# A change to a kernel

A Trainium2 kernel in raw Bass. Each change is traced through the code before it is run; then its result is given, and at the end why.

## The inputs

The reference program's inputs, by name, type and shape:

~~~text
x: float32 [8, 256, 128]
ctx_1024: float32 [8, 256, 128]
mask_BxS2_ik0: int32 [8, 256]
mask_BxSxS2_fk1: float32 [8, 256, 256]
L0_attn_Wq: float32 [128, 128]
L0_attn_Wk: float32 [128, 128]
L0_attn_Wv: float32 [128, 128]
L0_attn_Wo: float32 [128, 128]
L0_xattn_Wq: float32 [128, 128]
L0_xattn_bq: float32 [128]
L0_xattn_Wk: float32 [128, 128]
L0_xattn_bk: float32 [128]
L0_xattn_Wv: float32 [128, 128]
L0_xattn_bv: float32 [128]
L0_xattn_Wo: float32 [128, 128]
L0_xattn_bo: float32 [128]
L0_ffn_w_gate: float32 [512, 128]
L0_ffn_w_up: float32 [512, 128]
L0_ffn_w_down: float32 [128, 512]
L1_attn_norm_w: float32 [4, 128]
L1_attn_norm_b: float32 [4, 128]
L1_attn_in_proj_w: float32 [4, 128, 512]
L1_attn_conv_w: float32 [4, 256, 4]
L1_attn_conv_b: float32 [4, 256]
L1_attn_xproj_w: float32 [4, 256, 96]
L1_attn_dtproj_w: float32 [4, 64, 256]
L1_attn_dtproj_b: float32 [4, 256]
L1_attn_A_log: float32 [4, 256, 16]
L1_attn_skip_D: float32 [4, 256]
L1_attn_out_proj_w: float32 [4, 256, 128]
L1_attn_fn_w: float32 [128]
L1_attn_fn_b: float32 [128]
L1_xattn_w_q: float32 [16, 128, 64]
L1_xattn_w_k: float32 [16, 128, 64]
L1_xattn_w_v: float32 [16, 128, 64]
L1_xattn_w_o: float32 [16, 64, 128]
L1_ffn_router_w: float32 [8, 128]
L1_ffn_router_b: float32 [8]
L1_ffn_expert_w: float32 [8, 128, 128]
L1_ffn_expert_b: float32 [8, 128]
~~~

## The kernel

This version passes the check below. Parts that the changes do not touch are left out, as marked.

~~~python
from contextlib import ExitStack
import concourse.bass as bass
from concourse import mybir
ALU = mybir.AluOpType
ACT = mybir.ActivationFunctionType
AX = mybir.AxisListType
F32 = mybir.dt.float32
BF16 = mybir.dt.bfloat16
I32 = mybir.dt.int32
ds = bass.ds
P = 128
B = 8
L = 256
T = B * L
NT = T // P
CH = 512
HALF = 1024
NH = 16
# ... lines 19 to 26 left out
NE = 8
class Chip:
# ... lines 29 to 32 left out
        self.made = []
    def sb(self, name, shape, dt=F32):
        return self.ctx.enter_context(self.nc.sbuf_tensor(name, shape, dt))
    def psb(self, bank):
        return self.ps[:, bank, :].bitcast(BF16)
class Stage:
    def __init__(self, chip, name):
        self.nc, self.name, self.ctx = chip.nc, name, ExitStack()
        self.whole, self.made = chip.whole, chip.made
# ... lines 42 to 46 left out
    def sb(self, name, shape, dt=F32):
        return self.ctx.enter_context(self.nc.sbuf_tensor(f"{self.name}_{name}", shape, dt))
    def sem(self, name):
        made = self.whole.enter_context(self.nc.semaphore(f"{self.name}_{name}"))
        self.made.append(made)
        return made
def constants(c):
# ... lines 54 to 61 left out
    with Stage(c, "const") as s:
        made = s.sem("made")
        with nc.Block() as block:
            @block.gpsimd
            def _(pool):
# ... lines 67 to 73 left out
                pool.affine_select(out=c.ident[:, :], in_=c.ident[:, :], compare_op=ALU.not_equal, fill=1.0,
                                   base=0, pattern=[[-1, P]], channel_multiplier=1).then_inc(made, 1)
                pool.affine_select(out=c.centre[:, :], in_=c.centre[:, :], compare_op=ALU.not_equal,
                                   fill=1.0 - 1.0 / P, base=0, pattern=[[-1, P]],
                                   channel_multiplier=1).then_inc(made, 1)
# ... lines 79 to 81 left out
def load_stage(c, g):
    nc = c.nc
    with Stage(c, "load") as s:
# ... lines 85 to 112 left out
        banks = [jobs[i:i + 4] for i in range(0, len(jobs), 4)]
        with nc.Block() as block:
# ... lines 115 to 121 left out
            def _(act):
# ... lines 123 to 129 left out
                for n in range(1, 8, 2):
                    act.wait_ge(turned, n + 1)
                    dst = c.cT if n < 4 else c.xT
                    act.activation(dst[:, (n % 4) * CH:(n % 4 + 1) * CH], c.ps[:, n % 4, :], ACT.Copy).then_inc(copied_act, 1)
# ... lines 134 to 139 left out
                for h in range(4):
                    act.wait_ge(lnv_done, h + 1)
                    act.activation(rstd[:, h * CH:(h + 1) * CH], lnv[:, h * CH:(h + 1) * CH], ACT.Exp,
                                   scale=-0.5).then_inc(rstd_done, 1)
# ... lines 144 to 188 left out
            def _(dve):
                for n in range(0, 8, 2):
                    dve.wait_ge(turned, n + 1)
                    dst = c.cT if n < 4 else c.xT
                    dve.tensor_copy(dst[:, (n % 4) * CH:(n % 4 + 1) * CH], c.ps[:, n % 4, :]).then_inc(copied_dve, 1)
                dve.wait_ge(mask_read, 16)
                dve.tensor_scalar(c.maskrow[:, :, :], mi[:, :, :], 0.0, MASKED, ALU.is_equal, ALU.mult).then_inc(mask_done, 1)
                dve.wait_ge(mask_done, 1)
                dve.tensor_reduce(c.present[:, :], c.maskrow[:, :, :], AX.X, ALU.max).then_inc(mask_done, 1)
# ... lines 198 to 200 left out
                dve.reciprocal(absent[:, :], c.present[:, :]).then_inc(mask_done, 1)
                dve.wait_ge(mask_done, 4)
                dve.tensor_tensor(c.present[:, :], c.present[:, :], absent[:, :], ALU.mult).then_inc(mask_done, 1)
                dve.wait_ge(weights_in, 16 * 13)
                for k, src in enumerate((wg[:, 0:4, :], wg[:, 4:8, :], wd[:, :])):
                    dve.tensor_reduce(part[:, k:k + 1], src, AX.XY if k < 2 else AX.X, ALU.add,
                                      apply_absolute_value=True).then_inc(sums, 1)
                for h in range(4):
                    dve.wait_ge(rstd_done, h + 1)
                    dve.tensor_tensor(c.xn[:, h * CH:(h + 1) * CH], c.ps[:, 4 + h, :], rstd[:, h * CH:(h + 1) * CH],
                                      ALU.mult).then_inc(normed, 1)
                for n in (8, 9):
                    a = n - 8
                    dve.wait_ge(turned, n + 1)
                    dve.tensor_copy(c.wqk[:, 2 * a:2 * a + 2, :], c.ps[:, n % 4, 0:2 * P]
                                    .rearrange("p (a d) -> p a d", a=2)).then_inc(step, 1)
                    dve.tensor_copy(c.wvo[:, 2 * a:2 * a + 2, :], c.ps[:, n % 4, 2 * P:4 * P]
# ... lines 218 to 225 left out
                dve.tensor_scalar(c.wmean[:, :], c.ps[:, 4, 0:3], 1.0 / (F * P), 1e-5, ALU.mult, ALU.max).then_inc(step, 1)
                dve.wait_ge(step, 3)
                dve.reciprocal(wscale[:, :], c.wmean[:, :]).then_inc(step, 1)
                dve.wait_ge(step, 4)
                for k, src in enumerate((wg[:, 0:4, :], wg[:, 4:8, :], wd[:, :])):
# ... lines 231 to 233 left out
                    dve.tensor_scalar(w, src, wscale[:, k:k + 1], ROUND, ALU.mult, ALU.add).then_inc(step, 1)
# ... lines 235 to 237 left out
                for k, dst in enumerate((wgq[:, 0:4, :], wgq[:, 4:8, :], wdq[:, :])):
# ... lines 239 to 241 left out
                    dve.tensor_scalar(dst, w, -1.0, None, ALU.max).then_inc(ternary, 1)
# ... lines 243 to 246 left out
                dve.tensor_scalar(c.bqk[:, 0:1], c.bqk[:, 0:1], 8.0 ** -0.5, None, ALU.mult).then_inc(qcopied, 1)
class Norm:
    def __init__(self, c, sq, lnv, rstd):
        self.c, self.sq, self.lnv, self.rstd = c, sq, lnv, rstd
        self.base = 4 * c.norms
        c.norms += 1
    def on_tensor(self, pe):
        c, base = self.c, self.base
        centred, squared, var_done, _, _, _, done = c.norm_sems
        for h in range(4):
            pe.matmul(c.ps[:, h, :], c.centre[:, :], c.xT[:, h * CH:(h + 1) * CH], start=True, stop=True).then_inc(centred, 1)
        for h in range(4):
            pe.wait_ge(squared, base + h + 1)
            pe.matmul(c.ps[:, 4 + h, :], c.average[:, :], self.sq[:, h * CH:(h + 1) * CH],
                      start=True, stop=True).then_inc(var_done, 1)
        pe.wait_ge(done, base + 4)
    def on_scalar(self, act):
        c, base = self.c, self.base
        centred, squared, var_done, lnv_done, rstd_done, _, _ = c.norm_sems
        for h in range(4):
            act.wait_ge(centred, base + h + 1)
            act.activation(self.sq[:, h * CH:(h + 1) * CH], c.ps[:, h, :], ACT.Square).then_inc(squared, 1)
        for h in range(4):
            act.wait_ge(var_done, base + h + 1)
            act.activation(self.lnv[:, h * CH:(h + 1) * CH], c.ps[:, 4 + h, :], ACT.Ln, bias=c.eps[:, 0:1]).then_inc(lnv_done, 1)
        for h in range(4):
            act.wait_ge(lnv_done, base + h + 1)
            act.activation(self.rstd[:, h * CH:(h + 1) * CH], self.lnv[:, h * CH:(h + 1) * CH], ACT.Exp,
                           scale=-0.5).then_inc(rstd_done, 1)
    def on_vector(self, dve):
        c, base = self.c, self.base
        _, _, _, _, rstd_done, _, done = c.norm_sems
        for h in range(4):
            dve.wait_ge(rstd_done, base + h + 1)
            dve.tensor_tensor(c.xn[:, h * CH:(h + 1) * CH], c.ps[:, h, :], self.rstd[:, h * CH:(h + 1) * CH],
                              ALU.mult).then_inc(done, 1)
        dve.wait_ge(done, base + 4)
def norm_stage(c, name, src, dst, gain=None, bias=None, add_to=None, prefetch=None, cleared=()):
    nc = c.nc
    with Stage(c, name) as s:
# ... lines 287 to 289 left out
        centred, squared, var_done, lnv_done, rstd_done, scaled, done = c.norm_sems
        base = 4 * c.norms
        c.norms += 1
        with nc.Block() as block:
            if prefetch:
                @block.sync
                def _(sp):
                    prefetch(sp)
                @block.gpsimd
                def _(pool):
                    for made in cleared:
                        pool.sem_clear(made)
            @block.tensor
            def _(pe):
                for h in range(4):
                    pe.matmul(c.ps[:, h, :], c.centre[:, :], src[:, h * CH:(h + 1) * CH],
                              start=True, stop=True).then_inc(centred, 1)
                for h in range(4):
                    pe.wait_ge(squared, base + h + 1)
                    pe.matmul(c.ps[:, 4 + h, :], c.average[:, :], sq[:, h * CH:(h + 1) * CH],
                              start=True, stop=True).then_inc(var_done, 1)
            @block.scalar
            def _(act):
                for h in range(4):
                    act.wait_ge(centred, base + h + 1)
                    act.activation(sq[:, h * CH:(h + 1) * CH], c.ps[:, h, :], ACT.Square).then_inc(squared, 1)
                for h in range(4):
                    act.wait_ge(var_done, base + h + 1)
                    act.activation(lnv[:, h * CH:(h + 1) * CH], c.ps[:, 4 + h, :], ACT.Ln,
                                   bias=c.eps[:, 0:1]).then_inc(lnv_done, 1)
                for h in range(4):
                    act.wait_ge(lnv_done, base + h + 1)
                    act.activation(rstd[:, h * CH:(h + 1) * CH], lnv[:, h * CH:(h + 1) * CH], ACT.Exp,
                                   scale=-0.5).then_inc(rstd_done, 1)
            @block.vector
            def _(dve):
                for h in range(4):
                    cols = slice(h * CH, (h + 1) * CH)
                    dve.wait_ge(rstd_done, base + h + 1)
                    if add_to is None and gain is None:
                        dve.tensor_tensor(dst[:, cols], c.ps[:, h, :], rstd[:, cols], ALU.mult).then_inc(done, 1)
                        continue
                    dve.tensor_tensor(sq[:, cols], c.ps[:, h, :], rstd[:, cols], ALU.mult).then_inc(scaled, 1)
                    dve.wait_ge(scaled, 2 * h + 1)
                    dve.tensor_scalar(lnv[:, cols], sq[:, cols], gain, bias, ALU.mult, ALU.add).then_inc(scaled, 1)
                    dve.wait_ge(scaled, 2 * h + 2)
                    dve.tensor_tensor(add_to[:, cols], add_to[:, cols], lnv[:, cols], ALU.add).then_inc(done, 1)
# ... lines 337 to 541 stand in the diff
    small = not masked_rows
    W = NH * D
    OG = W // P
    QB = max(1, OG // 2)
    NQK = 2 * QB
    NV = max(1, 2 * W // CH)
    NP = NQK + NV
    GRP = 4 if small else 2
    NG = NH // GRP
    NO = 1 if small else 4
    RP, RT = 8, 8
    LAG = 4
    FIRST_UNIT = NH // 2
    SCALE = float(D) ** -0.5
    O0 = 4
    WO = 5 if small else 7
    wq, wk, wv, wo = weights
    m = None if small else c.mask1
    def head(n):
        return 4 * (n % 4) + n // 4 if small else n
    with Stage(c, name) as s:
        cb = s.sb("cb", [P, L])
        q = s.sb("q", [P, 2, OG, L])
        mx = s.sb("mx", [P, 2, 2])
        den = s.sb("den", [P, RP, 2])
        rec = s.sb("rec", [P, RP, 2])
        pr = s.sb("pr", [P, RP, 2, L])
        pT = s.sb("pT", [P, RT, 2, L])
        oT = s.sb("oT", [P, OG, L])
        sm = s.sb("sm", [P, 2, 2, L])
        if masked_rows:
            k = s.sb("k", [P, 2, NH, L])
            v = s.sb("v", [P, 2, 2, W])
            neg = s.sb("neg", [P, 2, L])
        else:
            k = s.sb("k", [P, 2, L])
            v = s.sb("v", [P, 2, 2, 4, 160])
            mr = s.sb("mr", [P, 2, L])
            km = s.sb("km", [P, 2, NH, L])
            mine = s.sb("mine", [P, NH])
        (consts, ctx_in, proj, evac, neg_done, km_done, scores, s_free, shifted, max_done,
         exp_done, rec_done, pr_done, turned, pT_done, pv, oT_done, out_done, x_done) = (s.sem(n) for n in (
            "consts ctx_in proj evac neg_done km_done scores s_free shifted max_done exp_done "
            "rec_done pr_done turned pT_done pv oT_done out_done x_done").split())
        flat = pr[:, :, :, :].rearrange("p a t k -> p (a t k)")
        norm = Norm(c, flat[:, 0:T], flat[:, T:2 * T], pT[:, 0:RT // 2, :, :].rearrange("p a t q -> p (a t q)"))
        def looped(eng, body):
            body(0, 0, True, True, False)
            body(1, 1, True, False, False)
            with eng.Fori(1, B // 2 - 1) as i:
                body(i * 2, 0, False, False, False)
                body(i * 2 + 1, 1, False, False, False)
            body(B - 2, 0, False, False, False)
            body(B - 1, 1, False, False, True)
# ... lines 596 to 602 left out
        def groups(n, b, p, first):
            done = n - LAG
            if done <= 0:
                if first or done % GRP or done + NH <= 0:
                    return []
                return [((done + NH) // GRP - 1, b - 1, 1 - p, False)]
            return [(done // GRP - 1, b, p, first)] if done % GRP == 0 and done <= NH else []
        with nc.Block() as block:
            @block.gpsimd
            def _(pool):
                if small:
                    pool.memset(v[:, :, :, :], 0.0).then_inc(consts, 1)
                    pool.memset(mine[:, :], 1.0).then_inc(consts, 1)
                    pool.wait_ge(consts, 2)
                    pool.affine_select(out=mine[:, :], in_=mine[:, :], compare_op=ALU.is_ge, fill=0.0, base=0,
                                       pattern=[[-D, NH]], channel_multiplier=1).then_inc(consts, 1)
                    pool.wait_ge(consts, 3)
                    pool.affine_select(out=mine[:, :], in_=mine[:, :], compare_op=ALU.is_ge, fill=0.0, base=D - 1,
                                       pattern=[[D, NH]], channel_multiplier=-1).then_inc(consts, 1)
                else:
                    pool.memset(k[:, :, :], 0.0).then_inc(consts, 1)
                def body(b, p, fresh, first, last):
                    for n in range(NH):
                        pool.wait_ge(rec_done, b * NH + n + 1)
                        r = n % RP
                        pool.tensor_tensor(pr[:, r, :, :], pr[:, r, :, :],
                                           rec[:, r, :].unsqueeze(2).broadcast_to([P, 2, L]), ALU.mult).then_inc(pr_done, 1)
                looped(pool, body)
            @block.tensor
            def _(pe):
# ... lines 633 to 635 left out
                def project(b, n, first, second):
                    bank = c.ps[:, 6 + n % 2, :]
                    if n >= 2:
                        pe.wait_ge(evac, b * NP + n - 1)
                    elif not first:
                        pe.wait_ge(evac, b * NP)
                    if 6 + n == WO and not first and not second:
                        pe.wait_ge(x_done, b - 1)
                    if n < NQK:
                        w, src = (wq, c.xn) if n < QB else (wk, c.cT)
                        for j in range(min(2, OG)):
                            gr = 2 * (n % QB) + j
                            mm = pe.matmul(bank[:, j * L:(j + 1) * L], w[:, gr * P:(gr + 1) * P],
                                           src[:, ds(b * L, L)], start=True, stop=True)
                    else:
                        if n == NQK:
                            pe.wait_ge(ctx_in, b + 1)
                        if small:
                            for t in range(2):
                                mm = pe.matmul(bank[:, t * P:(t + 1) * P], cb[:, t * P:(t + 1) * P], wv,
                                               start=True, stop=True)
                        else:
                            t, half = divmod(n - NQK, 2)
                            mm = pe.matmul(bank, cb[:, t * P:(t + 1) * P], wv[:, half * CH:(half + 1) * CH],
                                           start=True, stop=True)
                    mm.then_inc(proj, 1)
                def score(b, p, n, first):
                    bank = c.ps[:, n % 2, :]
                    if n == 0:
                        pe.wait_ge(evac, b * NP + NQK)
                    if n >= 2 or not first:
                        pe.wait_ge(max_done if small else s_free, b * NH + n - 1)
                    h = head(n)
                    if small:
                        pe.wait_ge(km_done, b * NH + n + 1)
                    for t in range(2):
                        if small:
                            mm = pe.matmul(bank[:, t * L:(t + 1) * L], q[:, p, 0, t * P:(t + 1) * P], km[:, p, h, :],
                                           start=True, stop=True)
                        else:
                            mm = pe.matmul(bank[:, t * L:(t + 1) * L], q[:, p, h // 2, t * P:(t + 1) * P],
                                           k[:, p, h, :], start=True, stop=True)
                    mm.then_inc(scores, 1)
                def turn(b, n, first):
# ... lines 680 to 682 left out
                    for kt in range(2):
                        for t in range(2):
                            mm = pe.transpose(c.ps[:, 2 + n % 2, kt * L + t * P:kt * L + (t + 1) * P],
                                              pr[:, n % RP, t, kt * P:(kt + 1) * P], c.ident[:, :])
                    mm.then_inc(turned, 1)
                def weigh(b, p, g, first):
                    if g == 0:
                        pe.wait_ge(evac, b * NP + NP)
                        if small and not first:
                            pe.wait_ge(oT_done, b)
                    if not small and g % 2 == 0 and (g >= 4 or not first):
                        pe.wait_ge(oT_done, b * NO + g // 2 - 1)
                    pe.wait_ge(pT_done, b * NH + (g + 1) * GRP)
                    for kt in range(2):
                        for n in range(g * GRP, (g + 1) * GRP):
                            h = head(n)
                            if small:
                                i, a = h // 4, h % 4
                                mm = pe.matmul(c.ps[32 * i:32 * i + 32, O0, 0:L], v[:, p, kt, i, 32 * a:32 * a + 32],
                                               pT[:, n % RT, kt, :], start=(g == 0 and kt == 0),
                                               stop=(g == NG - 1 and kt == 1), skip_group_check=True)
                            else:
                                r = h % 2
                                at = (h // 2 % 2) * L
                                mm = pe.matmul(c.ps[64 * r:64 * r + 64, O0 + h // 4 % 2, at:at + L],
                                               v[:, p, kt, h * D:(h + 1) * D], pT[:, n % RT, kt, :],
                                               start=(kt == 0), stop=(kt == 1))
                    mm.then_inc(pv, 1)
                def out_projection(b, fresh, last):
                    pe.wait_ge(oT_done, b * NO)
                    if not fresh:
                        pe.wait_ge(x_done, b - 1)
                    if not small and not last:
                        pe.wait_ge(evac, b * NP + NP)
                    for gr in range(OG):
                        mm = pe.matmul(c.ps[:, WO, 0:L], wo[:, gr * P:(gr + 1) * P], oT[:, gr, :],
                                       start=(gr == 0), stop=(gr == OG - 1))
                    mm.then_inc(out_done, 1)
# ... lines 721 to 727 left out
                def body(b, p, fresh, first, last):
                    for n in range(NH):
                        score(b, p, n, first)
                        if not last:
                            for a in units(n):
                                project(b + 1, a, False, first)
                        if n == LAG + 3 and not first:
                            out_projection(b, fresh, False)
                        step(b, p, n, first)
# ... lines 737 to 740 left out
            def evacuate_turned(eng, b, n, first):
                eng.wait_ge(turned, b * NH + n + 1)
                if n >= RT or not first:
                    eng.wait_ge(pv, b * NG + (n - RT) // GRP + 1)
                src = c.ps[:, 2 + n % 2, :]
                dst = pT[:, n % RT, :, :].rearrange("p t q -> p (t q)")
                if small:
                    eng.tensor_copy(dst, src).then_inc(pT_done, 1)
# ... lines 749 to 751 left out
            def _(act):
                norm.on_scalar(act)
                def evacuate(b, p, n, first, second):
                    act.wait_ge(proj, b * NP + n + 1)
                    bank = c.ps[:, 6 + n % 2, :]
                    if n < NQK:
                        scale = SCALE if n < QB else 1.0
# ... lines 759 to 765 left out
                        else:
# ... lines 767 to 770 left out
                            for r in range(2) if n >= QB else ():
                                row = slice(64 * r, 64 * r + 64)
# ... lines 773 to 798 left out
                def body(b, p, fresh, first, last):
                    for n in range(NH):
                        if not last:
                            for a in units(n):
                                evacuate(b + 1, 1 - p, a, False, first)
                        if small and n + 4 < NH:
                            keys_of_head(b, p, n + 4)
                        elif small and not last:
                            if n + 4 == NH:
                                act.wait_ge(evac, b * NP + NP + NQK)
                            keys_of_head(b + 1, 1 - p, n + 4 - NH)
                        step(b, p, n, first)
                        if n >= RP or not first:
                            act.wait_ge(turned, b * NH + n - RP + 1)
                        act.wait_ge(max_done, b * NH + n + 1)
                        for t in range(2):
                            a = act.activation(pr[:, n % RP, t, :], sm[:, n % 2, t, :], ACT.Exp,
                                               bias=mx[:, n % 2, t:t + 1], scale=-1.0,
                                               accum_out=den[:, n % RP, t:t + 1])
                        a.then_inc(exp_done, 1)
                        if n == 4 and not last:
                            act.wait_ge(proj, b * NP + NP)
                            act.activation(cb[:, :], c.cT[:, ds(b * L + L, L)], ACT.Copy).then_inc(ctx_in, 1)
# ... lines 822 to 825 left out
            def _(dve):
                norm.on_vector(dve)
                def maximum(b, p, n, first):
                    dve.wait_ge(scores, b * NH + n + 1)
                    bank = c.ps[:, n % 2, :].rearrange("p (t k) -> p t k", t=2)
# ... lines 831 to 841 left out
                def invert(b, n, first):
                    dve.wait_ge(exp_done, b * NH + n + 1)
                    if n >= RP or not first:
                        dve.wait_ge(pr_done, b * NH + n - RP + 1)
                    dve.reciprocal(rec[:, n % RP, :], den[:, n % RP, :]).then_inc(rec_done, 1)
# ... lines 847 to 875 left out
                def body(b, p, fresh, first, last):
                    if masked_rows:
                        if not first:
                            dve.wait_ge(max_done, b * NH)
                        dve.tensor_scalar(neg[:, :, :], m[:, ds(b * 2, 2), :], 1.0, 1.0e8,
                                          ALU.subtract, ALU.mult).then_inc(neg_done, 1)
                        dve.wait_ge(neg_done, b + 1)
                    for n in range(NH):
                        maximum(b, p, n, first)
                        step(b, p, n, first)
                        if n == LAG + 4 and not first:
                            finish(b)
# ... lines 888 to 891 left out
def ffn_stage(c):
# ... lines 893 to 895 left out
    with Stage(c, "ffn") as s:
# ... lines 897 to 918 left out
        def looped(eng, step):
            for t in range(FIRST):
                step(t, t % 2, t)
            with eng.Fori(FIRST // 2, LAST // 2) as i:
                for p in range(2):
                    step(i * 2 + p, p, FIRST)
            for t in range(LAST, LAST + 3):
                step(t, t % 2, t)
# ... lines 927 to 1049 left out
def mamba_stage(c, g):
    nc = c.nc
    XB = RANK + 2 * NS
    QUARTERS = 4
# ... lines 1054 to 1070 left out
    with Stage(c, "ma") as s:
# ... lines 1072 to 1079 left out
        A = s.sb("A", [P, 2, 2, GQ, NO])
# ... lines 1081 to 1132 left out
        with nc.Block() as block:
# ... lines 1134 to 1190 left out
            def _(pool):
# ... lines 1192 to 1197 left out
                pool.affine_select(out=fold[:, :], in_=fold[:, :], compare_op=ALU.is_ge, fill=0.0,
                                   base=0, pattern=[[-NI, E32]], channel_multiplier=1).then_inc(consts, 1)
                pool.wait_ge(consts, 4)
                pool.affine_select(out=fold[:, :], in_=fold[:, :], compare_op=ALU.is_ge, fill=0.0,
                                   base=NI - 1, pattern=[[NI, E32]], channel_multiplier=-1).then_inc(consts, 1)
# ... lines 1203 to 1256 left out
            def _(pe):
# ... lines 1258 to 1297 left out
                def out_projection(f):
                    b = (f // QUARTERS) % 2
                    pe.wait_ge(gated, 2 * f + 2)
                    for h in range(2):
                        mm = pe.matmul(c.ps[:, PA, :], w_out[:, b, h, :], z[:, f % 3, h, :], start=(h == 0), stop=(h == 1))
                    mm.then_inc(out_ps, 1)
# ... lines 1304 to 1357 left out
            def _(act):
                def decay(k):
# ... lines 1360 to 1369 left out
                    for a in range(2):
                        no = 2 * np_ + a
                        e = act.activation(c.ps[:, 2 * (k % 2) + a, :], dtR[:, unit(f, h), q, :], ACT.Exp,
                                           scale=A[:, (f // QUARTERS) % 2, h, q, no:no + 1])
# ... lines 1374 to 1515 left out
def expert_stage(c):
    nc = c.nc
    xn = c.xn
    with Stage(c, "moe") as s:
# ... lines 1520 to 1523 left out
        before = s.sb("before", [P, NE, NE])
# ... lines 1525 to 1532 left out
        consts, logits, step, exp_done, picked, turned, pT_done, spread, masked, used, acc = (s.sem(x) for x in (
            "consts", "logits", "step", "exp_done", "picked", "turned", "pT_done", "spread", "masked", "used", "acc"))
        out_done, routed, biased = s.sem("out_done"), s.sem("routed"), s.sem("biased")
        part_1, left, part_2, part_3 = s.sem("part_1"), s.sem("left"), s.sem("part_2"), s.sem("part_3")
        NI = 2 * NE
# ... lines 1538 to 1540 left out
        with nc.Block() as block:
            @block.gpsimd
            def _(pool):
# ... lines 1544 to 1546 left out
                pool.affine_select(out=before[:, :, :], in_=before[:, :, :], compare_op=ALU.is_gt, fill=0.0, base=0,
                                   pattern=[[1, NE], [-1, NE]], channel_multiplier=0).then_inc(consts, 1)
# ... lines 1549 to 1677 left out
def decoder_kernel(nc, g):
    with ExitStack() as ctx:
        c = Chip(nc, ctx)
        c.ps = ctx.enter_context(nc.psum_tensor("ps", [P, 8, CH], F32))
        c.xT = c.sb("xT", [P, T])
        c.cT = c.sb("cT", [P, T])
        c.xn = c.sb("xn", [P, T])
        c.norm_sems = [ctx.enter_context(nc.semaphore(f"norm_{n}")) for n in ("centred", "squared", "var_done", "lnv_done", "rstd_done",
# ... lines 1686 to 1698 left out
            c.wvo = c.sb("wvo", [P, 4, P])
            c.wqk = c.sb("wqk", [P, 4, P])
# ... lines 1701 to 1718 left out
        W = NH * 64
# ... lines 1720 to 1761 left out
~~~

## The check

Each version is built for the chip and then run in the instruction-level simulator with its race detector on. The run must end, and the outputs must be finite and agree with the reference within bounds. A version can fail by a data race, a semaphore race, a deadlock, NaN or inf, wrong values, a read of memory that it has not written, or a refusal by the build. The simulator fills memory that was never written with NaN and refuses most reads of bytes that still belong to an earlier tile.

## Change 1, to the kernel above

~~~diff
--- before.py
+++ after.py
@@ -337,205 +337,244 @@
 def linear_attention_stage(c):
     nc = c.nc
     D = P // NH
-    RS = 8
+    RS = 16
     GRP = 4
     NG = NH // GRP
-    def head(n):
-        return 4 * (n % 4) + n // 4
+    NPAIR = NH // 2
     with Stage(c, "la") as s:
-        xb = s.sb("xb", [P, 2, L])
         low = s.sb("low", [P, 2 * L])
         qk = s.sb("qk", [P, 2, 2, L])
-        qm = s.sb("qm", [P, 2, NH, L])
+        qm = s.sb("qm", [P, 2, 4, L])
         cum = s.sb("cum", [P, L])
         qc = s.sb("qc", [P, L])
         rec = s.sb("rec", [P, 2, L])
         v = s.sb("v", [P, 2, 2, 4, 160])
-        sc = s.sb("sc", [P, RS, 3 * P])
-        tri = s.sb("tri", [P, 3, P])
+        sc = s.sb("sc", [P, RS, 3, P])
+        tri = s.sb("tri", [P, P])
         ones = s.sb("ones", [P, L])
-        mine = s.sb("mine", [P, NH])
+        mine = s.sb("mine", [P, 4, 4])
+        member = s.sb("member", [P, 4])
         group = s.sb("group", [P, NH, D])
         on = s.sb("on", [P, L])
-        (made, x_in, proj, v_proj, low_done, exp_done, feat, cum_done, qc_done, den_done, rec_done, v_done, qm_done,
-         scores, sc_done, pv, scaled, on_done, out_done, x_done) = (s.sem(n) for n in (
-            "made x_in proj v_proj low_done exp_done feat cum_done qc_done den_done rec_done v_done qm_done "
-            "scores sc_done pv scaled on_done out_done x_done").split())
-        def looped(eng, body):
-            body(0, 0, True, True, False)
-            body(1, 1, True, False, False)
-            with eng.Fori(1, B // 2 - 1) as i:
-                body(i * 2, 0, False, False, False)
-                body(i * 2 + 1, 1, False, False, False)
-            body(B - 2, 0, False, False, False)
-            body(B - 1, 1, False, False, True)
+        (made, proj, v_proj, low_done, exp_done, feat, cum_done, qc_done, den_done, rec_done, v_done, qm_done,
+         scores, sc_dve, sc_act, pv, scaled, on_done, out_done, x_done, member_done) = (s.sem(n) for n in (
+            "made proj v_proj low_done exp_done feat cum_done qc_done den_done rec_done v_done qm_done "
+            "scores sc_dve sc_act pv scaled on_done out_done x_done member_done").split())
+        PV, W = 6, 7
+        def tokens(b):
+            return slice(b * L, (b + 1) * L)
+        def banks(j):
+            return slice(2 * (j % 3), 2 * (j % 3) + 2)
+        def slots(j):
+            return slice(2 * (j % NPAIR), 2 * (j % NPAIR) + 2)
         with nc.Block() as block:
             @block.gpsimd
             def _(pool):
-                pool.memset(tri[:, :, :], 1.0).then_inc(made, 1)
+                pool.memset(tri[:, :], 1.0).then_inc(made, 1)
                 pool.memset(v[:, :, :, :, :], 0.0).then_inc(made, 1)
-                pool.memset(mine[:, :], 1.0).then_inc(made, 1)
+                pool.memset(mine[:, :, :], 1.0).then_inc(made, 1)
                 pool.memset(group[:, :, :], 1.0).then_inc(made, 1)
                 pool.memset(ones[:, :], 1.0).then_inc(made, 1)
                 pool.wait_ge(made, 5)
-                for k in (0, 2):
-                    pool.affine_select(out=tri[:, k, :], in_=tri[:, k, :], compare_op=ALU.is_ge, fill=0.0,
-                                       base=0, pattern=[[1, P]], channel_multiplier=-1).then_inc(made, 1)
-                for dst, rest in ((mine[:, :], []), (group[:, :, :], [[0, D]])):
+                pool.affine_select(out=tri[:, :], in_=tri[:, :], compare_op=ALU.is_ge, fill=0.0,
+                                   base=0, pattern=[[1, P]], channel_multiplier=-1).then_inc(made, 1)
+                for dst, pattern in ((mine[:, :, :], [[-D, 4], [-4 * D, 4]]), (group[:, :, :], [[-D, NH], [0, D]])):
                     pool.affine_select(out=dst, in_=dst, compare_op=ALU.is_ge, fill=0.0, base=0,
-                                       pattern=[[-D, NH]] + rest, channel_multiplier=1).then_inc(made, 1)
-                pool.wait_ge(made, 9)
-                for dst, rest in ((mine[:, :], []), (group[:, :, :], [[0, D]])):
+                                       pattern=pattern, channel_multiplier=1).then_inc(made, 1)
+                pool.wait_ge(made, 8)
+                for dst, pattern in ((mine[:, :, :], [[D, 4], [4 * D, 4]]), (group[:, :, :], [[D, NH], [0, D]])):
                     pool.affine_select(out=dst, in_=dst, compare_op=ALU.is_ge, fill=0.0, base=D - 1,
-                                       pattern=[[D, NH]] + rest, channel_multiplier=-1).then_inc(made, 1)
+                                       pattern=pattern, channel_multiplier=-1).then_inc(made, 1)
+                def weighted_q(b):
+                    pool.wait_ge(cum_done, b + 1)
+                    if b >= 1:
+                        pool.wait_ge(den_done, b)
+                    pool.tensor_tensor(qc[:, :], qk[:, b % 2, 0, :], cum[:, :], ALU.mult).then_inc(qc_done, 1)
+                def add_eps(b):
+                    pool.wait_ge(scaled, b + 1)
+                    pool.tensor_scalar(on[:, :], on[:, :], 1e-12, None, ALU.add).then_inc(on_done, 1)
+                weighted_q(0)
+                for b in range(B):
+                    if b >= 1:
+                        add_eps(b - 1)
+                    if b + 1 < B:
+                        weighted_q(b + 1)
+                add_eps(B - 1)
             @block.tensor
             def _(pe):
-                def project(b, p, first):
-                    pe.wait_ge(x_in, b + 1)
-                    if not first:
-                        pe.wait_ge(feat, b)
+                def project(b):
+                    if b >= 1:
                         pe.wait_ge(v_done, b)
+                        pe.wait_ge(rec_done, b)
+                    if b >= 3:
+                        pe.wait_ge(x_done, b - 2)
                     for k in range(2):
-                        mm = pe.matmul(c.ps[:, 6, k * L:(k + 1) * L], c.wqk[:, k, :], xb[:, p, :], start=True, stop=True)
+                        mm = pe.matmul(c.ps[:, W, k * L:(k + 1) * L], c.wqk[:, k, :], c.xn[:, tokens(b)], start=True, stop=True)
                     mm.then_inc(proj, 1)
+                def project_values(b):
+                    pe.wait_ge(feat, b + 1)
                     for t in range(2):
-                        mm = pe.matmul(c.ps[:, 7, t * P:(t + 1) * P], xb[:, p, t * P:(t + 1) * P], c.wvo[:, 0, :],
+                        mm = pe.matmul(c.ps[:, W, t * P:(t + 1) * P], c.xn[:, b * L + t * P:b * L + (t + 1) * P], c.wvo[:, 0, :],
                                        start=True, stop=True)
                     mm.then_inc(v_proj, 1)
-                def denominator(b, first):
+                def denominator(b):
                     pe.wait_ge(qc_done, b + 1)
-                    if not first:
-                        pe.wait_ge(rec_done, b)
-                    pe.matmul(c.ps[:, 4, 0:L], group[:, :, :].rearrange("p h d -> p (h d)"), qc[:, :],
+                    pe.wait_ge(v_done, b + 1)
+                    pe.matmul(c.ps[:, W, L:2 * L], group[:, :, :].rearrange("p h d -> p (h d)"), qc[:, :],
                               start=True, stop=True).then_inc(den_done, 1)
-                def score(b, p, n, first):
-                    h = head(n)
-                    bank = c.ps[:, n % 2, :]
-                    pe.wait_ge(qm_done, b * NH + n + 1)
-                    if n >= 2 or not first:
-                        pe.wait_ge(sc_done, b * NH + n - 1)
-                    pe.matmul(bank[:, 0:L], qk[:, p, 1, 0:P], qm[:, p, h, :], start=True, stop=True)
-                    pe.matmul(bank[:, L:L + P], qk[:, p, 1, P:L], qm[:, p, h, P:L],
-                              start=True, stop=True).then_inc(scores, 1)
-                def weigh(b, p, g, fresh):
+                def score(b, m):
+                    j = b * NPAIR + m
+                    a, p = m // 2, b % 2
+                    pe.wait_ge(qm_done, 4 * b + a + 1)
+                    if j >= 3:
+                        pe.wait_ge(sc_act, j - 2)
+                    for kt in range(2):
+                        for r in range(2):
+                            i = 2 * (m % 2) + r
+                            row = slice(32 * i, 32 * i + 32)
+                            mm = pe.matmul(c.ps[:, 2 * (j % 3) + r, 2 * kt * P:2 * P + kt * P],
+                                           qk[row, p, 1, kt * P:(kt + 1) * P], qm[row, p, a, kt * P:L], start=True, stop=True)
+                    mm.then_inc(scores, 1)
+                def weigh(b, g):
+                    p = b % 2
                     if g == 0:
                         pe.wait_ge(v_done, b + 1)
-                        if not fresh:
-                            pe.wait_ge(scaled, b - 1)
-                    pe.wait_ge(sc_done, b * NH + (g + 1) * GRP)
+                        if b >= 1:
+                            pe.wait_ge(scaled, b)
+                    pe.wait_ge(sc_dve, b * NPAIR + 2 * g + 2)
+                    pe.wait_ge(sc_act, b * NPAIR + 2 * g + 2)
                     for kt in range(2):
-                        for n in range(g * GRP, (g + 1) * GRP):
-                            h = head(n)
-                            i, a = h // 4, h % 4
-                            mm = pe.matmul(c.ps[32 * i:32 * i + 32, 2 + p, kt * P:L], v[:, p, kt, i, 32 * a:32 * a + 32],
-                                           sc[:, n % RS, 0:L] if kt == 0 else sc[:, n % RS, L:L + P],
+                        for i in range(4):
+                            n = g * GRP + i
+                            mm = pe.matmul(c.ps[32 * i:32 * i + 32, PV, kt * P:L],
+                                           v[:, p, kt, i, 32 * g:32 * g + 32],
+                                           sc[:, n % RS, 0:2, :].rearrange("p a q -> p (a q)") if kt == 0 else sc[:, n % RS, 2, :],
                                            start=(g == 0 and kt == 0), stop=(g == NG - 1 and kt == 1),
                                            skip_group_check=True)
                     mm.then_inc(pv, 1)
-                def out_projection(b, fresh):
-                    pe.wait_ge(on_done, b)
-                    if not fresh:
-                        pe.wait_ge(x_done, b - 1)
-                    pe.matmul(c.ps[:, 5, 0:L], c.wvo[:, 1, :], on[:, :], start=True, stop=True).then_inc(out_done, 1)
-                pe.wait_ge(made, 11)
-                project(0, 0, True)
-                denominator(0, True)
-                def body(b, p, fresh, first, last):
-                    for n in range(NH):
-                        score(b, p, n, first)
-                        if n == 1 and not first:
-                            weigh(b - 1, 1 - p, NG - 1, True)
-                        if n == 3 and not last:
-                            project(b + 1, 1 - p, False)
-                        if n == 6 and not first:
-                            out_projection(b, fresh)
-                        if n > GRP and n % GRP == 1:
-                            weigh(b, p, n // GRP - 1, fresh)
-                        if n == 12 and not last:
-                            denominator(b + 1, False)
-                looped(pe, body)
-                weigh(B - 1, 1, NG - 1, True)
-                out_projection(B, False)
+                def out_projection(b):
+                    pe.wait_ge(on_done, b + 1)
+                    if b + 1 < B:
+                        pe.wait_ge(v_done, b + 2)
+                        pe.wait_ge(rec_done, b + 2)
+                    else:
+                        pe.wait_ge(x_done, b)
+                    pe.matmul(c.ps[:, W, 0:L], c.wvo[:, 1, :], on[:, :], start=True, stop=True).then_inc(out_done, 1)
+                pe.wait_ge(made, 10)
+                project(0)
+                project_values(0)
+                denominator(0)
+                for b in range(B):
+                    for m in range(NPAIR):
+                        score(b, m)
+                        if m == 0 and b >= 1:
+                            weigh(b - 1, NG - 1)
+                        if m == 1 and b + 1 < B:
+                            project(b + 1)
+                        if m == 3 and b + 1 < B:
+                            project_values(b + 1)
+                        if m in (3, 5, 7):
+                            weigh(b, m // 2 - 1)
+                        if m == 4 and b + 1 < B:
+                            denominator(b + 1)
+                        if m == 6 and b >= 1:
+                            out_projection(b - 1)
+                weigh(B - 1, NG - 1)
+                out_projection(B - 1)
             @block.scalar
             def _(act):
-                def copy_x(b, p, fresh):
-                    if not fresh:
-                        act.wait_ge(v_proj, b - 1)
-                    act.activation(xb[:, p, :], c.xn[:, ds(b * L, L)], ACT.Copy).then_inc(x_in, 1)
-                def prepare(b, p, fresh):
+                def exponentials(b):
                     act.wait_ge(proj, b + 1)
-                    act.activation(low[:, :], c.ps[:, 6, :], ACT.Relu, scale=-1.0).then_inc(low_done, 1)
+                    if b >= 1:
+                        act.wait_ge(feat, b)
+                    act.activation(low[:, :], c.ps[:, W, :], ACT.Relu, scale=-1.0).then_inc(low_done, 1)
                     act.wait_ge(low_done, b + 1)
                     act.activation(low[:, :], low[:, :], ACT.Exp, scale=-1.0).then_inc(exp_done, 1)
+                def values(b):
                     act.wait_ge(v_proj, b + 1)
-                    if not fresh:
-                        act.wait_ge(pv, b * NG - NG)
-                    act.activation(v[:, p, :, :, :].rearrange("p t i (a c) -> p (t i) a c", c=40)[:, :, :, 0:D],
-                                   c.ps[:, 7, 0:L].rearrange("p (i a d) -> p i a d", a=4, d=D), ACT.Copy).then_inc(v_done, 1)
+                    if b >= 2:
+                        act.wait_ge(pv, (b - 1) * NG)
+                    act.activation(v[:, b % 2, :, :, :].rearrange("p t i (a c) -> p (t i) a c", c=40)[:, :, :, 0:D],
+                                   c.ps[:, W, 0:L].rearrange("p (i a d) -> p i a d", a=4, d=D), ACT.Copy).then_inc(v_done, 1)
+                def own_rows(b, a):
                     act.wait_ge(feat, b + 1)
-                    if not fresh:
-                        act.wait_ge(scores, b * NH - NH)
-                    for n in range(NH):
-                        h = head(n)
-                        act.activation(qm[:, p, h, :], qk[:, p, 0, :], ACT.Copy, scale=mine[:, h:h + 1]).then_inc(qm_done, 1)
-                act.wait_ge(made, 11)
-                copy_x(0, 0, True)
-                copy_x(1, 1, True)
-                prepare(0, 0, True)
-                prepare(1, 1, True)
-                copy_x(2, 0, False)
-                prepare(2, 0, False)
-                copy_x(3, 1, False)
-                with act.Fori(1, B // 2 - 1) as i:
-                    for p in range(2):
-                        prepare(i * 2 + p + 1, 1 - p, False)
-                        copy_x(i * 2 + p + 2, p, False)
-                prepare(B - 1, 1, False)
+                    if b >= 2:
+                        act.wait_ge(scores, (b - 1) * NPAIR)
+                    act.activation(qm[:, b % 2, a, :], qk[:, b % 2, 0, :], ACT.Copy, scale=member[:, a:a + 1]).then_inc(qm_done, 1)
+                def keep_full(b, m):
+                    j = b * NPAIR + m
+                    act.wait_ge(sc_dve, j + 1)
+                    if j >= NPAIR:
+                        act.wait_ge(pv, (j - NPAIR) // 2 + 1)
+                    act.activation(sc[:, slots(j), 1, :], c.ps[:, banks(j), P:2 * P], ACT.Copy).then_inc(sc_act, 1)
+                exponentials(0)
+                act.wait_ge(member_done, 1)
+                act.wait_ge(made, 10)
+                for a in range(4):
+                    own_rows(0, a)
+                values(0)
+                for b in range(B):
+                    for m in range(NPAIR):
+                        keep_full(b, m)
+                        if b + 1 < B:
+                            if m == 1:
+                                exponentials(b + 1)
+                            if m >= 4:
+                                own_rows(b + 1, m - 4)
+                            if m == 4:
+                                values(b + 1)
             @block.vector
             def _(dve):
-                def features(b, p):
+                def features(b):
+                    p = b % 2
                     dve.wait_ge(exp_done, b + 1)
-                    dve.scalar_tensor_tensor(out=qk[:, p, :, :].rearrange("p a l -> p (a l)"), in0=c.ps[:, 6, :],
+                    if b >= 2:
+                        dve.wait_ge(scores, (b - 1) * NPAIR)
+                        dve.wait_ge(qc_done, b - 1)
+                        dve.wait_ge(qm_done, 4 * (b - 1))
+                    dve.scalar_tensor_tensor(out=qk[:, p, :, :].rearrange("p a l -> p (a l)"), in0=c.ps[:, W, :],
                                              scalar=0.0, in1=low[:, :], op0=ALU.max, op1=ALU.add).then_inc(feat, 1)
                     dve.wait_ge(feat, b + 1)
+                    if b >= 1:
+                        dve.wait_ge(qc_done, b)
                     dve.tensor_tensor_scan(cum[:, :], ones[:, :], qk[:, p, 1, :], 0.0, ALU.mult, ALU.add).then_inc(cum_done, 1)
-                    dve.wait_ge(cum_done, b + 1)
-                    dve.tensor_tensor(qc[:, :], qk[:, p, 0, :], cum[:, :], ALU.mult).then_inc(qc_done, 1)
-                def invert(b, p):
+                def invert(b):
                     dve.wait_ge(den_done, b + 1)
-                    dve.reciprocal(rec[:, p, :], c.ps[:, 4, 0:L]).then_inc(rec_done, 1)
-                def keep_causal(b, n, first):
-                    dve.wait_ge(scores, b * NH + n + 1)
-                    if n >= RS or not first:
-                        dve.wait_ge(pv, b * NG + (n - RS) // GRP + 1)
-                    dve.tensor_tensor(sc[:, n % RS, :], c.ps[:, n % 2, 0:3 * P], tri[:, :, :].rearrange("p a q -> p (a q)"),
-                                      ALU.mult).then_inc(sc_done, 1)
-                def divide(b, p):
+                    dve.reciprocal(rec[:, b % 2, :], c.ps[:, W, L:2 * L]).then_inc(rec_done, 1)
+                def keep_causal(b, m):
+                    j = b * NPAIR + m
+                    dve.wait_ge(scores, j + 1)
+                    if j >= NPAIR:
+                        dve.wait_ge(pv, (j - NPAIR) // 2 + 1)
+                    dve.tensor_tensor(sc[:, slots(j), 0:3:2, :],
+                                      c.ps[:, banks(j), 0:3 * P].rearrange("p r (a q) -> p r a q", a=3)[:, :, 0:3:2, :],
+                                      tri[:, :].unsqueeze(1).unsqueeze(1).broadcast_to([P, 2, 2, P]), ALU.mult).then_inc(sc_dve, 1)
+                def divide(b):
+                    p = b % 2
                     dve.wait_ge(pv, b * NG + NG)
                     dve.wait_ge(rec_done, b + 1)
-                    dve.tensor_tensor(on[:, :], c.ps[:, 2 + p, 0:L], rec[:, p, :], ALU.mult).then_inc(scaled, 1)
-                    dve.wait_ge(scaled, b + 1)
-                    dve.tensor_scalar(on[:, :], on[:, :], 1e-12, None, ALU.add).then_inc(on_done, 1)
+                    if b >= 1:
+                        dve.wait_ge(out_done, b)
+                    dve.tensor_tensor(on[:, :], c.ps[:, PV, 0:L], rec[:, p, :], ALU.mult).then_inc(scaled, 1)
                 def finish(b):
                     dve.wait_ge(out_done, b + 1)
-                    dve.tensor_tensor(c.xT[:, ds(b * L, L)], c.xT[:, ds(b * L, L)], c.ps[:, 5, 0:L],
-                                      ALU.add).then_inc(x_done, 1)
-                dve.wait_ge(made, 11)
-                features(0, 0)
-                invert(0, 0)
-                def body(b, p, fresh, first, last):
-                    for n in range(NH):
-                        keep_causal(b, n, first)
-                        if n == 2 and not first:
-                            divide(b - 1, 1 - p)
-                        if n == 7 and not first:
+                    dve.tensor_tensor(c.xT[:, tokens(b)], c.xT[:, tokens(b)], c.ps[:, W, 0:L], ALU.add).then_inc(x_done, 1)
+                dve.wait_ge(made, 10)
+                dve.tensor_reduce(member[:, :], mine[:, :, :], AX.X, ALU.add).then_inc(member_done, 1)
+                features(0)
+                invert(0)
+                for b in range(B):
+                    for m in range(NPAIR):
+                        keep_causal(b, m)
+                        if m == 2 and b >= 1:
+                            divide(b - 1)
+                        if m == 2 and b + 1 < B:
+                            features(b + 1)
+                        if m == 5 and b + 1 < B:
+                            invert(b + 1)
+                        if m == 7 and b >= 1:
                             finish(b - 1)
-                        if n == 8 and not last:
-                            features(b + 1, 1 - p)
-                        if n == 13 and not last:
-                            invert(b + 1, 1 - p)
-                looped(dve, body)
-                divide(B - 1, 1)
+                divide(B - 1)
                 finish(B - 1)
 def cross_attention_stage(c, name, D, masked_rows, weights):
     nc = c.nc
~~~

### Trace

1. Inventory, in diff order.
- Constants: RS goes 8 to 16, and NPAIR=8 is new. `xb` is gone, and `qm` shrinks to [P,2,4,L]. `sc` becomes [P,16,3,P], `tri` [P,P], `mine` [P,4,4], and `member` is new.
- Semaphores: `x_in` and `sc_done` are gone; `sc_dve`, `sc_act` and `member_done` are new.
- Banks: scores use 0 to 5 in pairs, PV=6 and W=7.
- Pool: new masks, `weighted_q` and `add_eps`.
- PE: projections, denominator and out projection all write bank 7. Scores use 32-row tiles, and weigh writes bank 6.
- ACT: exponentials, values, `own_rows` and `keep_full`.
- DVE: member reduce, features, invert, causal mask, divide and finish. The loops are unrolled.

2. Do the setup counts agree? Five memsets, then `tri` and two selects give 8, which is `wait_ge(made, 8)`. Two more give 10, the value all readers wait for. For `mine`, D=8 and the selects keep 0 <= p-8x-32y <= 7. The reduction over y gives `member[p,a]`=1 for head a of every 32-row group. ACT waits for `member_done` and `made` before use, so every byte has a writer first.

3. Does space grow? `sc` gains 12288 bytes per partition, while `qm` loses 24576 and `xb` 2048. The total falls.

4. Do score shapes and tiles fit? Take b=0, m=3, so a=1 and i=2,3, on rows 64:96 and 96:128. The outputs go to banks 0 and 1 (j%3=0). kt=0 writes columns 0:256 from `qm[...,0:L]`, and kt=1 writes 256:384 from 128 queries. The two row tiles use different banks, as the Trainium skill's PSUM page requires of row tiles that write at the same time. Each `start=True` clears bits only, and the column sets are disjoint. The increment sits on the last matmul; matmuls complete in program order.

5. Can bank reuse race? j=3 waits `sc_act >= 1`. `keep_full` for j=0 waits `sc_dve >= 1`, so both readers of banks 0 and 1 are finished. At j=63 the wait is 61, covering j=60. DVE and ACT touch one pair's banks in turn, and different pairs occupy different banks within the three-pair window. This place is ordered.

6. Are `sc` contents and reuse right? DVE writes blocks 0 and 2 with the triangle, and ACT writes block 1, the full one. Head i of group g lands in slot 2(2g+i//2)+i%2 = 4g+i, as `n = g * GRP + i` reads it. j=8 reuses slots 0 and 1 after `pv >= 1`; j=15 waits for 4. Weigh waits for both counters at 8b+2g+2. The value slice 32g:32g+32 holds head g at 40g, offset 8g, as the output rows need. Operand views match: [2,2,128] for DVE (PSUM input, SBUF output, broadcast `tri`) and [2,128] for ACT. Neither has two PSUM tensor inputs.

7. Is bank 6 guarded? `weigh(b,0)` waits `scaled >= b`, after `divide(b-1)`. Divide waits `pv >= 4b` for that index, posted by weigh at m=0. The column tiles start in their own quadrants and later matmuls accumulate. That is sound.

8. `qm`, `qk`, `cum`, `qc`, `on`: `own_rows(2,0)` waits `scores >= 8`, all of batch 0. `features(2)` waits `scores >= 8`, `qc_done >= 1` and `qm_done >= 4`. The scan for b waits `qc_done >= b`, and `weighted_q(b)` waits `den_done >= b`. `divide(b)` waits `out_done >= b` before rewriting `on`. Pool's eps add waits `scaled`, and its result reaches PE by `on_done`.

9. Does anything cycle? In iteration b, PE at m=1 projects b+1, ACT after m=1 makes exponentials, and DVE after m=2 divides and makes features. PE at m=3 projects values, ACT after `keep_full(b,4)` copies them, and PE at m=4 has already issued score 4 before waiting `v_done >= b+2`. Pool does `add_eps(b-1)` and then `weighted_q(b+1)`, both fed by DVE m=2. Every wait looks backwards, so there is no cycle.

10. Bank 7 in iteration b has this intended order: project(b+1), exponentials, features, values projection, values copy, denominator(b+1), `invert(b+1)`, out_projection(b-1), finish(b-1). Up to the denominator each step waits for the previous reader: `feat` for the values projection, `v_done >= b+2` for the denominator. At b=2, project(3) waits `v_done >= 3`, `rec_done >= 3` and `x_done >= 1`, which covers finish(0).

11. Does out projection wait for the inversion just before it? The code is `pe.wait_ge(v_done, b + 2)` and `pe.wait_ge(rec_done, b + 2)`, called as `out_projection(b - 1)`. At iteration 1 the argument is 0, so the waits are `v_done >= 2` and `rec_done >= 2`. `rec_done` reaches 2 with `invert(1)`, which ran in iteration 0. The inversion now pending is `invert(2)`, which posts the third increment. The wait is one short. For `v_done` the shortfall is covered, since denominator(2) already waited for 3.

12. Can another wait order `invert(2)` before that matmul? DVE issues it after `keep_causal(1,5)`. PE before the out projection has passed score(1,6), j=14, waiting `sc_act >= 12`, which is pair j=11 (m=3). `weigh(1,1)` at m=5 waits `sc_dve` and `sc_act >= 12`, the same pair. `on_done >= 1` comes from `add_eps(0)`, behind `divide(0)` at DVE m=2. None reaches DVE m=5. `den_done` only orders PE before DVE. In the other direction `invert(2)` waits `den_done >= 3`, not `out_done`, so nothing places it after the matmul.

13. What is touched? `invert(2)` reads `c.ps[:, W, L:2 * L]` while PE writes `c.ps[:, W, 0:L]`, on the same bank and all four quadrants. The columns are disjoint, but the PSUM page counts a TensorE write beside a VectorE read of one bank and quadrant as a collision, whatever the columns. The gap repeats for b=1 to 6. At b=7 the argument 6 asks for `rec_done >= 8`, the last, and is right.

14. The remaining bank 7 place: at b=7 no project waits for finish(5). Score(7,6) waits `sc_act >= 60`, hence `sc_dve` from DVE work issued after finish(5) on its in-order queue. The final out projection waits `x_done >= 7`. Both are closed.

15. Weighing: arithmetic, slots and progress hold. The one fault is the unordered pair in bank 7, `invert(b+1)` against `out_projection(b-1)`, first at iteration 1. Bytes do not overlap, so values would likely stay right if it went unseen, and weigh's eight matmuls may put time between the two. A detector that judges PSUM by bank should report it. The forecast is a data race of the bank-conflict kind.

Verdict before the run: it fails with a data race (chance of passing: 24 in 100).

### Result

The version failed with a data race.

~~~text
PsumBankConflict: PSUM bank conflict (core 0): PE WRITE(ps) and the earlier DVE READ(ps) both use PSUM bank 7, partitions 0-31, and nothing orders them: the earlier instruction is DVE instruction #60 and engine PE is only synchronized with DVE instructions through #58.
Prior Instruction I-1605 : DVE Reciprocal wait:S[la_den_done]>=3 out=[dt.float32@la_rec_set:[[512, 128], [1, 256]]] in=[dt.float32@ps_set+3840:[[4096, 128], [1, 256]]]  update:S[la_rec_done]++1
Current Instruction I-556 :  PE Matmult wait:S[la_rec_done]>=2 out=[dt.float32@ps_set+3584:[[4096, 128], [1, 256]]] in=[dt.float32@la_on_set:[[256, 128], [1, 256]], dt.float32@wvo_set+128:[[512, 128], [1, 128]]] start_tensor_calc=True stop_tensor_calc=True tile_size=(128, 128) tile_position=(0, 0)  update:S[la_out_done]++1
~~~

## Trying a fix

Steps 11 to 13 found this. The current instruction, the Matmult waiting `la_rec_done>=2`, is `out_projection(0)`; the prior Reciprocal waiting `la_den_done>=3` is `invert(2)`. PE is synchronized only through DVE #58, not #60. The wait must count the pending inversion, capped at B, and its `v_done` twin likewise.

~~~diff
--- before.py
+++ after.py
@@ -456,6 +456,6 @@
                     pe.wait_ge(on_done, b + 1)
                     if b + 1 < B:
-                        pe.wait_ge(v_done, b + 2)
-                        pe.wait_ge(rec_done, b + 2)
+                        pe.wait_ge(v_done, min(b + 3, B))
+                        pe.wait_ge(rec_done, min(b + 3, B))
                     else:
                         pe.wait_ge(x_done, b)
~~~

The waits become 3 for `out_projection(0)` and stay 8 for `out_projection(6)`, so each matmul follows the last inversion issued before it. No cycle arises: `invert(b+1)` follows `keep_causal(b,5)` and the denominator at m=4, both fed before PE reaches m=6, and it does not wait for `out_done`. The other printed handovers of banks 6 and 7 trace as ordered. What remains is a fault the first stop hid, in values or in a later batch. Chance of passing: 87 in 100.

The patched version passed the check.

The run confirms that the order closes the conflict and that nothing it hid stops the simulator; the patched version was not run on a chip. The patch cures the fault. It gives up the overlap of the out projection with the pending inversion, which one shared bank forbids. The raised `v_done` wait adds no order: at each of these calls `denominator` has already waited for that count.

## Why change 1 failed

The deciding rule is the Trainium skill's PSUM page's: two engines on one bank and quadrant need an order, whatever the columns. Before the change the denominator had bank 4 and the out projection bank 5, so the inversion and the out projection's matmul shared no bank.

A chip can be harmed when the accesses overlap: the page reports `PSUM_COLLISION`, status 1004 and wrong reads. Whether they overlap in time here was not run.

The trace in hindsight. The forecast was right. Step 11 decided it by evaluating the wait with the actual call argument, and step 13 applied the bank rule to disjoint columns. Step 12 looked for other paths and counted `sc_act >= 12` for j=14 rightly, which ends at j=11. It left out the furthest one, `v_done >= 3` at `denominator(2)`: ACT posts that count after `keep_full(1, 4)`, so it reaches j=12. That still stops short of DVE m=5, and the step's conclusion holds.

The result settles step 15's doubt whether the checker judges PSUM by bank. The closures of steps 4 to 9 and 14 were not contradicted. The patched version passed with the score, weigh and `sc` code unchanged, which supports them in the simulator only.

To carry over. When work from separate PSUM banks is merged into one bank, list its accesses in issue order and evaluate each wait with the actual call argument. It, or an earlier wait of the same engine, must cover the other engine's latest earlier access to that bank in any quadrant that both touch, even in disjoint columns.
